# A change to a kernel

A Trainium2 kernel in raw Bass. Each change is traced through the code before it is run; then its result is given, and at the end why.

## The inputs

From the reference program:

~~~python
kernel_name = 'mk_macaron_d1_jaxref_r8_247ae2'
_drawn_inputs = setup_inputs
def setup_inputs(seed: int=0):
    np.random.seed(seed)
    _w = jnp.asarray
    def _L0_attn_setup():
        import jax, jax.numpy as jnp
        import numpy as np
        N_HEAD = 16
        def _phi(x):
            return jax.nn.silu(x) + 1.0
        key = jax.random.key(seed)
        ks = jax.random.split(key, 8)
        B, T, D = (8, 512, 128)
        s = 0.02
        return {'x': jax.random.normal(ks[0], (B, T, D), jnp.float32), 'Wq': jax.random.normal(ks[1], (D, D), jnp.float32) * s, 'bq': jax.random.normal(ks[2], (D,), jnp.float32) * s, 'Wk': jax.random.normal(ks[3], (D, D), jnp.float32) * s, 'Wv': jax.random.normal(ks[4], (D, D), jnp.float32) * s, 'bv': jax.random.normal(ks[5], (D,), jnp.float32) * s, 'Wo': jax.random.normal(ks[6], (D, D), jnp.float32) * s, 'bo': jax.random.normal(ks[7], (D,), jnp.float32) * s}
    _L0_attn_in = _L0_attn_setup()
    def _L0_ffn_setup():
        import jax, jax.numpy as jnp
        import numpy as np
        B, S, H = (2, 256, 128)
        E_ROUTED = 8
        TOP_K = 2
        I = 256
        key = jax.random.key(seed)
        ks = jax.random.split(key, 9)
        s = 0.02
        return {'x': jax.random.normal(ks[0], (B, S, H), dtype=jnp.float32), 'shared_gate': jax.random.normal(ks[1], (I, H), dtype=jnp.float32) * s, 'shared_up': jax.random.normal(ks[2], (I, H), dtype=jnp.float32) * s, 'shared_down': jax.random.normal(ks[3], (H, I), dtype=jnp.float32) * s, 'gate_w': jax.random.normal(ks[4], (E_ROUTED, H, I), dtype=jnp.float32) * s, 'up_w': jax.random.normal(ks[5], (E_ROUTED, H, I), dtype=jnp.float32) * s, 'down_w': jax.random.normal(ks[6], (E_ROUTED, I, H), dtype=jnp.float32) * s, 'router_w': jax.random.normal(ks[7], (E_ROUTED, H), dtype=jnp.float32) * s, 'routing_bias': jnp.zeros((E_ROUTED,), dtype=jnp.float32)}
    _L0_ffn_in = _L0_ffn_setup()
    _d = {'L0_attn_x': _L0_attn_in['x'], 'L0_attn_Wq': _L0_attn_in['Wq'], 'L0_attn_bq': _L0_attn_in['bq'], 'L0_attn_Wk': _L0_attn_in['Wk'], 'L0_attn_Wv': _L0_attn_in['Wv'], 'L0_attn_bv': _L0_attn_in['bv'], 'L0_attn_Wo': _L0_attn_in['Wo'], 'L0_attn_bo': _L0_attn_in['bo'], 'L0_ffn_shared_gate': _L0_ffn_in['shared_gate'], 'L0_ffn_shared_up': _L0_ffn_in['shared_up'], 'L0_ffn_shared_down': _L0_ffn_in['shared_down'], 'L0_ffn_gate_w': _L0_ffn_in['gate_w'], 'L0_ffn_up_w': _L0_ffn_in['up_w'], 'L0_ffn_down_w': _L0_ffn_in['down_w'], 'L0_ffn_router_w': _L0_ffn_in['router_w'], 'L0_ffn_routing_bias': _L0_ffn_in['routing_bias']}
    _x0 = _d['L0_attn_x']
    _d['L0_attn_x'] = jax.random.normal(jax.random.fold_in(jax.random.key(seed), 1), (32, 256, 128), dtype=_x0.dtype)
    del _x0
    return _d
def setup_inputs(seed=0):
    import zlib
    import numpy as np
    out = dict(_drawn_inputs(seed))
    spreads = {'L0_ffn_routing_bias': (0.0, 0.8)}
    factors = {'L0_attn_bq': 22.833,
     'L0_attn_bo': 8.0,
     'L0_ffn_shared_gate': 8.0,
     'L0_ffn_shared_up': 8.0,
     'L0_ffn_shared_down': 8.0,
     'L0_ffn_gate_w': 8.0,
     'L0_ffn_up_w': 8.0,
     'L0_ffn_down_w': 8.0,
     'L0_ffn_router_w': 8.0}
    for name, (base, spread) in spreads.items():
        noise = np.random.default_rng([zlib.crc32(name.encode()), seed]).standard_normal(out[name].shape)
        drawn = base * np.exp(spread * noise) if base else spread * noise
        out[name] = jnp.asarray(drawn.astype(out[name].dtype))
    for name, factor in factors.items():
        out[name] = (out[name] * factor).astype(out[name].dtype)
    return out
~~~

## The kernel

This version passes the check below. Parts that the changes do not touch are left out, as marked.

~~~python
from contextlib import ExitStack
import concourse.bass as bass
from concourse import mybir
F32 = mybir.dt.float32
F32R = mybir.dt.float32r
BF16 = mybir.dt.bfloat16
I32 = mybir.dt.int32
ALU = mybir.AluOpType
ACT = mybir.ActivationFunctionType
AX_X = mybir.AxisListType.X
P = 128
SUB = 4
TT = P * SUB
JS = 2
ROWS = P * JS
EXPERTS = 9
ROUTED = EXPERTS - 1
PICKS = 2
# ... lines 19 to 21 left out
HEADS = 16
HEAD = P // HEADS
# ... lines 24 to 30 stand in the diff
SEND_RING = 6
XT_RING = 4
SEND_TO_RING = 4
TILES = 16
BATCHES = (((0,), (1,)) + tuple((t, t + 1) for t in range(2, TILES, 2)),
           tuple((t,) for t in range(TILES)))
MOST = max(len(b) for b in BATCHES[0]) * SUB
# ... lines 38 to 46 stand in the diff
def norm_calls():
    calls = [[(FFN, 0, t) for t in ts] for ts in ((0,), (1,), (2, 3), (4, 5), (6, 7), (8, 9, 10, 11), (12, 13, 14, 15))]
    groups = [[(ATTN, 1, t) for t in range(t0, t0 + 4)] for t0 in range(0, TILES, 4)]
    calls += [items for items in groups if items[-1][2] < LATE]
    for t in range(TILES):
        calls.append([(FFN, 1, t)])
        calls += [items for items in groups if LATE_TURN.get(items[-1][2]) == t]
    return calls
NORMS = norm_calls()
NORM_OF = {item: (q, i) for q, items in enumerate(NORMS) for i, item in enumerate(items)}
# ... lines 57 to 62 left out
ROUTE_STEPS = 26
LOGITS_READ, MASK_STEP, SAFE_STEP, RECIP_STEP, RANKS_READ = 2, 14, 17, 18, 20
NORM_STEPS, POWER_STEPS = 10, 2
# ... lines 66 to 71 left out
PAD_BLOCKS = 2 * ROUTED - 1
ROUND = 1.5 * 2.0 ** 23
FIRST_SLOTS, COUNTED = 17, 6
# ... lines 75 to 79 left out
                 (2, THEN): (27, 31), (3, THEN): (31, 35), (4, THEN): (35, 39), (5, THEN): (39, 41)})
TWO_BANKS_FROM = 2 * TILES - 2
# ... lines 82 to 93 stand in the diff
def macaron(nc, x_in, w_experts, router_wT, routing_bias, w_attn, bq, bv, bo, out):
    tokens = x_in.shape[0]
    tiles = TILES
    assert tokens == tiles * TT
    slots, entries = SLOTS, FULL_SLOTS + HALF_SLOTS
    assert entries == PICKS * tokens // ROWS + ROUTED - 1
    cells = tiles * ROUTED
    region = tokens + ROWS
# ... lines 102 to 104 left out
    x_rows = nc.dram_tensor("x_rows", (ROUTED * region + (ROUTED - 1) * ROWS, ROW), F32, kind="Internal").ap()
    y_rows = nc.dram_tensor("y_rows", (nobody + PAD_BLOCKS * ROWS, P), F32, kind="Internal").ap()
    y_tiles = y_rows[0:nobody].rearrange("(n w p s) d -> n p w (s d)", w=PICKS, p=P, s=SUB)
    with ExitStack() as ctx:
        def sb(name, shape, dt=F32):
            return ctx.enter_context(nc.sbuf_tensor(name, shape, dt))
        def bank(name):
            return ctx.enter_context(nc.psum_tensor(name, [P, 512], F32))
        def sem(name):
            return ctx.enter_context(nc.semaphore(name))
        def ring(n, name, shape, dt=F32):
            return [sb(f"{name}{i}", shape, dt) for i in range(n)]
        def sems(n, name):
            return [sem(f"{name}{i}") for i in range(n)]
# ... lines 119 to 136 left out
        ident = sb("ident", [P, P])
        before = sb("before", [P, P], BF16)
# ... lines 139 to 141 left out
        widths = (tiles * PICKS * SUB, ROUTED, cells + 3 * ROUTED, 1, ROUTED, PAD_BLOCKS * JS)
        starts = [sum(widths[:i]) for i in range(len(widths))]
        phi_q = two("phi_q", [P, TT])
        counting_i = phi_q[1][:].bitcast(I32)[:, 0:sum(widths)]
# ... lines 146 to 152 stand in the diff
        square = sb("square", [P, WIDEST])
        rstd = two("rstd", [P, WIDEST])
# ... lines 155 to 159 left out
        xn = two("xn", [P, SUB, P])
        xT_hi = ring(XT_RING, "xT_hi", [P, TT], F32R)
# ... lines 162 to 168 stand in the diff
            "p (b j d) -> p b j d", j=JS, d=ROW)
        z_part = sb("z_part", [P, MOST * ROUTED])
        z = sb("z", [P, MOST, ROUTED])
        score_square = sb("score_square", [P, PICKS, MOST])
        score_nudge = sb("score_nudge", [P, PICKS, MOST])
        score_safe = sb("score_safe", [P, PICKS, MOST])
        score_silu = sb("score_silu", [P, PICKS, MOST])
        score_recip = sb("score_recip", [P, PICKS, MOST])
        first_silu = sb("first_silu", [P, 1])
        prob = sb("prob", [P, PICKS, MOST])
# ... lines 179 to 185 left out
        inv_total = sb("inv_total", [P, MOST])
# ... lines 187 to 215 left out
        row_table = sb("row_table", [1, entries], I32)
        w_table = sb("w_table", [1, entries], I32)
        pad_table = sb("pad_table", [1, ROUTED], I32)
        silu_g = two("silu_g", [P, TT])
# ... lines 220 to 230 stand in the diff
        v_sb = [sb("v_sb", [P, SUB, P]), w_raw[0].rearrange("p (s d) -> p s d", s=SUB)]
        mixed_w = [w_raw, [phi_k[0].rearrange("p s d -> p (s d)"), v_sb[0].rearrange("p s d -> p (s d)")]]
# ... lines 233 to 238 left out
        slot_tr = [tr_bank, route_bank]
# ... lines 240 to 246 left out
        x_first, x_some, x_rest = sem("x_first"), sem("x_some"), sem("x_rest")
        router_loaded, attn_loaded, down_loaded = sem("router_loaded"), sem("attn_loaded"), sem("down_loaded")
        w_loaded = sems(2, "w_loaded")
        memsets, consts_ready, counted, pad_ready = sem("memsets"), sem("consts_ready"), sem("counted"), sem("pad_ready")
        counting_ready, cleared, pool_cleared = sem("counting_ready"), sem("cleared"), sem("pool_cleared")
        split_hi, split_lo = sem("split_hi"), sem("split_lo")
        bq_ready, ones_ready, bias_added = sem("bq_ready"), sem("ones_ready"), sem("bias_added")
        stats_done, norm_step, rstd_done = sem("stats_done"), sem("norm_step"), sem("rstd_done")
        xn_done, send_xn_done = sem("xn_done"), sem("send_xn_done")
# ... lines 256 to 262 stand in the diff
        gu_psum, silu_done, h_done = sem("gu_psum"), sem("silu_done"), sem("h_done")
        shared_psum, shared_added = sem("shared_psum"), sem("shared_added")
        rows_loaded, slot_gu_done = sems(ROW_RING, "rows_loaded"), sem("slot_gu_done")
# ... lines 266 to 272 stand in the diff
        first_added, both_added = sem("first_added"), sem("both_added")
        proj_psum = sem("proj_psum")
        q_silu_done, k_silu_done, v_done = sem("q_silu_done"), sem("k_silu_done"), sem("v_done")
        phi_q_done, phi_k_done = sem("phi_q_done"), sem("phi_k_done")
        kv_psum, kv_done, kvo_psum, kvo_done = sem("kv_psum"), sem("kv_done"), sem("kvo_psum"), sem("kvo_done")
        att_psum, x_attended = sem("att_psum"), sem("x_attended")
        stored = sem("stored")
# ... lines 280 to 286 left out
        def sent_count(f, t):
            n = f * tiles + t
            return (n // SEND_RING + 1) * SUB * PICKS * 16 if n >= 0 else 0
        def ring_of(f, t):
            return (f * tiles + t) % SEND_RING
# ... lines 292 to 312 left out
        def batch_no(f, b):
            return f * len(BATCHES[0]) + b
# ... lines 315 to 335 left out
        def y_sent_count(n):
            return (n // OUT_RING + 1) * JS * 16
        def last_slot(f, t):
            full = PICKS * TT // ROWS
            last_tile = BATCHES[f][BATCH_OF[f][t]][-1]
            bound = full * (last_tile + 1) + ROUTED - 2
            if last_tile < COUNTED:
                bound = min(bound + FIRST_SLOTS, full * COUNTED + ROUTED - 2)
            return max(place_of(min(bound, FULL_SLOTS - 1)), MIXED_AT[-1])
        def pick_places(f):
# ... lines 346 to 353 stand in the diff
            return places[f][0][t]
        def first_add(f, t):
            return places[f][1][t]
        def tables_count(f, s):
            return (2 * f + (1 if s < FIRST_SLOTS else 2)) * 32
# ... lines 359 to 362 left out
        def _(sp):
# ... lines 364 to 378 left out
            for e in range(1, EXPERTS):
                wait_count(sp, split_lo, 0 if e == 1 else split_expert(e - 2))
                sp.dma_start(w_raw[e % 2][:], w_experts[e, :, 0:2 * INNER]).then_inc(w_loaded[e % 2], 16)
                if e == 2:
                    sp.wait_ge(pad_ready, 1)
                    sp.dma_start(x_rows[ROUTED * region:].rearrange("(b p j) d -> p b (j d)", p=P, j=JS),
                                 nobody_pad.rearrange("p b j d -> p b (j d)")).then_inc(nobody_region, 16)
            def load_tables(f, first, last):
                sp.wait_ge(table_step, f * TABLE_STEPS + (FIRST_TABLE if first == 0 else TABLE_STEPS))
                for k, table in enumerate((row_table, w_table)):
                    sp.dma_start(table[0:1, first:last], slot_int[first:last, k:k + 1]).then_inc(tables_loaded, 16)
            def load_rows(f, s):
# ... lines 391 to 406 stand in the diff
                if m > 1:
                    sp.wait_ge(slot_u_psum, slot_of(f, MIXED_AT[m - 2]) + 1)
                for j, i in enumerate(half_entries(MIXED_AT[m])):
                    e = sp.value_load(w_table[0:1, i:i + 1], min_val=1, max_val=ROUTED)
                    sp.dma_start(mixed_w[q % 2][j][:], w_experts[bass.ds(e, 1), :, 0:2 * INNER].rearrange("e p n -> p (e n)")
                                 ).then_inc(mixed_w_loaded[q % 2], 16)
            def load_picks(f, t):
                n = f * tiles + t
                wait_count(sp, both_added, n - Y_RING + 1)
                last = slot_of(f, last_slot(f, t))
                for m in range(last - OUT_RING + 1, last + 1):
                    sp.wait_ge(y_sent[m % OUT_RING], y_sent_count(m))
                sp.dma_start(y_in[t % Y_RING], y_tiles[t]).then_inc(y_loaded[t % Y_RING], 16)
            def store_tile(t):
                sp.wait_ge(both_added, tiles + t + 1)
                sp.dma_start(out_view[t], x[:, t, :].rearrange("p (b n) -> p b n", b=2)).then_inc(stored, 16)
# ... lines 423 to 438 stand in the diff
                sp.wait_ge(padded, (f + 1) * ROUTED * 16)
                sp.wait_ge(nobody_region, 16)
                for t in range(tiles - SEND_RING, tiles):
                    sp.wait_ge(sent[ring_of(f, t)], sent_count(f, t))
                loads = [t for t in range(tiles) if load_place(f, t) < slots]
                stores = [t for t in range(tiles) if first_add(f, t) + ROW_RING - 1 < slots] if f else []
# ... lines 445 to 472 left out
        def _(pool):
            pool.iota(part(counting_i, 0), [[TT, PICKS], [PICKS * TT, tiles], [1, SUB]], base=0,
                      channel_multiplier=SUB).then_inc(counted, 1)
            pool.iota(part(counting_i, 1), [[region, ROUTED]], base=0, channel_multiplier=0).then_inc(counted, 1)
            pool.iota(part(counting_i, 2), [[0, tiles + 3], [1, ROUTED]], base=1, channel_multiplier=0).then_inc(counted, 1)
            pool.iota(part(counting_i, 3), [[1, 1]], base=0, channel_multiplier=1).then_inc(counted, 1)
            pool.iota(part(counting_i, 4), [[-1, ROUTED]], base=ROUTED, channel_multiplier=0).then_inc(counted, 1)
            pool.iota(part(counting_i, 5), [[ROWS, PAD_BLOCKS], [1, JS]], base=nobody,
                      channel_multiplier=JS).then_inc(counted, 1)
            pool.memset(ident[:], 0.0).then_inc(memsets, 1)
# ... lines 483 to 499 left out
            pool.memset(nobody_pad, 0.0).then_inc(pool_cleared, 1)
            pool.memset(pad[:], 0.0).then_inc(pool_cleared, 1)
# ... lines 502 to 504 left out
            def deviation(t):
                q = NORM_OF[(FFN, 1, t)][0]
                pool.wait_ge(norm_step, STEPS_BEFORE[q] + 1)
                for kind, f, s in NORMS[q - 2]:
                    if kind == FFN:
                        pool.wait_ge(send_xn_done, f * tiles + s + 1)
                pool.tensor_tensor(rstd[q % 2][:, 0:SUB], var[:], neg_half[:], ALU.pow).then_inc(rstd_done, 1)
            def ffn_tile(f, t):
# ... lines 513 to 519 stand in the diff
                        k = i * SUB + j
                        pool.indirect_dma_start(
                            x_rows, bass.IndirectOffsetOnAxis(ap=send_to[b % SEND_TO_RING][:, w, k:k + 1], axis=0),
                            send[ring_of(f, t)][:, w, j, :], None).then_inc(sent[ring_of(f, t)], 16)
                        if f == 1 and w * SUB + j + 1 == POWER_AFTER and t + LAG_G < tiles:
                            deviation(t + LAG_G)
# ... lines 526 to 536 stand in the diff
                    ffn_tile(f, t)
                for s in range(slots):
                    slot_tile(f, s)
        @block.scalar
        def _(act):
# ... lines 542 to 558 left out
            def normalise(t, subs=range(SUB)):
# ... lines 560 to 563 left out
                wait_count(act, xT_psum, TR[(ATTN, 1, t - 2)] + 1 if t > 1 else 0)
# ... lines 565 to 573 left out
            def send_normalised(f, t):
                item = (FFN, f, t)
                act.wait_ge(norm_step, normalised_after(item))
                wait_count(act, sent[ring_of(f, t)], sent_count(f, t - SEND_RING))
                if f == 1 and t == (RESULTS_TILE - tiles) % SEND_RING:
                    for m in range(slots - OUT_RING, slots):
                        act.wait_ge(y_sent[m % OUT_RING], y_sent_count(m))
# ... lines 581 to 585 left out
            def send_second(f, t):
                k = ring_of(f, t)
                act.wait_ge(send_xn_done, f * tiles + t + 1)
                act.activation(send[k][:, 1, :, 0:P], send[k][:, 0, :, 0:P], ACT.Copy).then_inc(send_copied, 1)
            def route_silu(f, b):
                n = len(BATCHES[f][b]) * SUB
                act.wait_ge(route_step, batch_no(f, b) * ROUTE_STEPS + SAFE_STEP)
# ... lines 593 to 600 left out
            def dispatch():
# ... lines 602 to 635 left out
                for b in range(WRITTEN_OUT, len(BATCHES[f])):
                    ts = BATCHES[f][b]
# ... lines 638 to 663 left out
            def slot_high(f, s):
# ... lines 665 to 667 left out
                act.activation(xT_hi[n % 2][:, 0:ROWS], slot_tr[n % 2][:, 0:ROWS], ACT.Copy).then_inc(slot_hi_done, 1)
            def mixed_copy(f, s):
# ... lines 670 to 674 left out
                act.activation(mixed_xT, slot_tr[n % 2][:, 0:ROWS], ACT.Copy).then_inc(slot_hi_done, 1)
# ... lines 676 to 767 left out
        def _(pe):
# ... lines 769 to 795 left out
            def router(f, t):
# ... lines 797 to 799 left out
                if i == 0 and batch_no(f, b) > 0:
                    pe.wait_ge(route_step, (batch_no(f, b) - 1) * ROUTE_STEPS + (RANKS_READ if f else LOGITS_READ))
# ... lines 802 to 811 left out
            def ranks(f, b):
                n = len(BATCHES[f][b]) * SUB
                mask_ = mask[len(BATCHES[f][b])]
                pe.wait_ge(route_step, batch_no(f, b) * ROUTE_STEPS + MASK_STEP)
# ... lines 816 to 839 left out
            def down_shared(f, t):
# ... lines 841 to 845 left out
                if f == 1:
                    pe.wait_ge(x_attended, min(t + LAG_G + 2, tiles))
# ... lines 848 to 856 left out
            def dispatch():
# ... lines 858 to 883 left out
                for b in range(WRITTEN_OUT, len(BATCHES[f])):
                    ts = BATCHES[f][b]
# ... lines 886 to 896 left out
                    if len(ts) > 1:
                        gate_up_tile(f, ts[1])
                        down_shared(f, ts[0])
                    if len(ahead) > 1:
                        router(f, ahead[1])
            def slot_transpose(f, s):
                n = slot_of(f, s)
                pe.wait_ge(rows_loaded[n % ROW_RING], rows_count(n))
# ... lines 905 to 911 stand in the diff
                par = n % 2
# ... lines 913 to 918 left out
                xs = (xT_hi[par][:, 0:ROWS], xT_lo[par][:, 0:ROWS])
# ... lines 920 to 938 left out
            def slot_down(f, s):
# ... lines 940 to 944 left out
                wait_count(pe, y_out_done, n - 1)
# ... lines 946 to 954 left out
            def slot_stage(f):
                pe.wait_ge(route_step, routed(f))
# ... lines 957 to 1009 left out
            def attend(t):
# ... lines 1011 to 1013 left out
                pe.wait_ge(shared_added, tiles + max(0, t - LAG_G - 1))
# ... lines 1015 to 1018 left out
            def middle():
                for i in range(TURNS.stop):
                    attn, proj, g, tr = 0 <= i < tiles, 0 <= i + 1 < tiles, 0 <= i - LAG_G < tiles, 0 <= i - LAG_T < tiles
                    if i == 0:
                        pe.wait_ge(y_out_done, slots)
# ... lines 1024 to 1056 left out
        def _(dve):
            stats_made = [0]
            stats_at = {}
            def norm_stats(item):
                kind, f, t = item
                q, i = NORM_OF[item]
                if kind == FFN and f == 0 and t in x_waits:
                    dve.wait_ge(*x_waits[t])
                if kind == FFN and f == 1:
                    dve.wait_ge(x_attended, t + 1)
                if kind == ATTN:
                    dve.wait_ge(both_added, t + 1)
                if q > 1 and stats_ring(q) < 2:
                    dve.wait_ge(norm_step, STEPS_BEFORE[q - 1])
                if stats_ring(q) == 2:
                    dve.wait_ge(norm_step, max([STEPS_BEFORE[r + 1] for r in range(q) if stats_ring(r) == 2], default=1))
                for j in range(0, SUB, 2):
                    last = dve.bn_stats(stats[stats_ring(q)][:, i * SUB + j:i * SUB + j + 2, :].rearrange("p b v -> p (b v)"),
                                        x[:, t, j * P:(j + 2) * P].rearrange("p (b d) -> p d b", b=2))
                last.then_inc(stats_done, 1)
                stats_made[0] += 1
                stats_at[item] = stats_made[0]
            def normaliser(q, first, last):
                n = len(NORMS[q]) * SUB
                rstd_, shift_ = rstd[q % 2][:, 0:n], shift[q % 2][:, 0:n]
                if NORMS[q][0][0] == ATTN:
                    k = NORMS[q][0][2] * SUB
                    rstd_, shift_ = attn_rstd[:, k:k + n], attn_shift[:, k:k + n]
                half, y, yy = half_var[:, 0:n], guess[:, 0:n], square[:, 0:n]
                mean, m2 = stats[stats_ring(q)][:, 0:n, 1], stats[stats_ring(q)][:, 0:n, 2]
                for step in range(first, last):
                    if step > 0:
                        dve.wait_ge(norm_step, STEPS_BEFORE[q] + step)
                    if step == 0:
                        dve.wait_ge(stats_done, max(stats_at[item] for item in NORMS[q]))
                        op = dve.tensor_scalar(half, m2, 0.5 / P, 0.5 * EPS, ALU.mult, ALU.add)
                    if step == 1:
                        op = dve.tensor_scalar(y.bitcast(I32), half.bitcast(I32), -0.5, HALF_RSQRT_MAGIC, ALU.mult, ALU.add)
                    if step == 2:
                        op = dve.tensor_tensor(yy, y, y, ALU.mult)
                    if step in (3, 7):
                        op = dve.tensor_tensor(yy, yy, half, ALU.mult)
                    if step == 4:
                        op = dve.scalar_tensor_tensor(out=yy, in0=yy, scalar=CUBIC, in1=yy, op0=ALU.subtract, op1=ALU.mult)
                    if step == 5:
                        op = dve.scalar_tensor_tensor(out=y, in0=yy, scalar=1.25, in1=y, op0=ALU.add, op1=ALU.mult)
                    if step == 6:
                        op = dve.scalar_tensor_tensor(out=yy, in0=y, scalar=-3.375, in1=y, op0=ALU.mult, op1=ALU.mult)
                    if step == 8:
                        for kind, f, t in NORMS[q - 2] if q > 1 else ():
                            if kind == FFN:
                                dve.wait_ge(send_xn_done, f * tiles + t + 1)
                        op = dve.scalar_tensor_tensor(out=rstd_, in0=yy, scalar=2.25, in1=y, op0=ALU.add, op1=ALU.mult)
                    if step == 9:
                        op = dve.scalar_tensor_tensor(out=shift_, in0=mean, scalar=-1.0, in1=rstd_,
                                                      op0=ALU.mult, op1=ALU.mult)
                    op.then_inc(norm_step, 1)
            def variance(t):
                q = NORM_OF[(FFN, 1, t)][0]
                dve.wait_ge(stats_done, stats_at[(FFN, 1, t)])
                wait_count(dve, rstd_done, t - LAG_G)
                dve.tensor_scalar(var[:], stats[q % 2][:, 0:SUB, 2], 1.0 / P, EPS, ALU.mult, ALU.add).then_inc(norm_step, 1)
            def shift_rows(t):
                q = NORM_OF[(FFN, 1, t)][0]
                dve.wait_ge(rstd_done, t - LAG_G + 1)
# ... lines 1122 to 1147 left out
            def route(f, b, first, last):
                ts = BATCHES[f][b]
# ... lines 1150 to 1157 left out
                def picks(a):
                    return a[:, :, 0:n]
# ... lines 1160 to 1166 left out
                for step in range(first, last):
                    if plain and step == 0:
                        dve.wait_ge(logits_psum, batch_no(f, b) + 1)
                        dve.tensor_tensor(grid(z), logits[:, :, 0:ROUTED], by_expert(bias_b[:]), ALU.add
                                          ).then_inc(route_step, LOGITS_READ)
                    if plain and step < LOGITS_READ:
                        continue
                    if step > 0:
                        dve.wait_ge(route_step, base + step)
                    if step == 0:
                        dve.wait_ge(logits_psum, batch_no(f, b) + 1)
# ... lines 1178 to 1206 left out
                    if step == 18:
                        dve.wait_ge(ranks_psum, batch_no(f, b) + 1)
# ... lines 1209 to 1217 left out
                    if step == 21:
                        for t in BATCHES[f][b - SEND_TO_RING] if b >= SEND_TO_RING else ():
                            dve.wait_ge(sent[ring_of(f, t)], sent_count(f, t))
                        op = dve.tensor_reduce(send_to[b % SEND_TO_RING][:, :, 0:n], pick_place[:, :, 0:n, :], AX_X, ALU.max)
                    if step == 22:
                        dve.wait_ge(score_silu_done, batch_no(f, b) + 1)
                        op = dve.tensor_tensor(picks(prob), picks(score_silu), picks(score_recip), ALU.mult)
                    if step == 23:
                        op = dve.tensor_tensor(total[:, 0:n], prob[:, 0, 0:n], prob[:, 1, 0:n], ALU.add)
# ... lines 1227 to 1242 stand in the diff
                        dve.wait_ge(mixed_ready, k)
                    if k == 0:
                        op = dve.tensor_scalar(is_half[:], slot_number, float(FULL_SLOTS), None, ALU.is_ge)
                    if k == 1:
                        op = dve.tensor_scalar(is_later[:], slot_number, float(FIRST_SLOTS), None, ALU.is_ge)
# ... lines 1248 to 1267 left out
            def first_table(f, first, last):
# ... lines 1269 to 1272 left out
                for k in range(first, last):
                    if k == 0:
                        dve.wait_ge(route_step, batch_no(f, nb) * ROUTE_STEPS)
# ... lines 1276 to 1333 left out
            def whole_table(f, first, last):
# ... lines 1335 to 1341 left out
                for k in range(first, last):
                    if k == 0:
                        dve.wait_ge(route_step, routed(f))
# ... lines 1345 to 1456 left out
            def add_pick(f, t, w):
                n = f * tiles + t
                if w == 0:
                    dve.wait_ge(y_loaded[t % Y_RING], (n // Y_RING + 1) * 16)
                else:
                    dve.wait_ge(first_added, n + 1)
                dve.tensor_tensor(x_tile(t), y_in[t % Y_RING][:, w, :], x_tile(t), ALU.add).then_inc((first_added, both_added)[w], 1)
# ... lines 1464 to 1466 left out
            def dispatch():
# ... lines 1468 to 1470 left out
                norm(1)
# ... lines 1472 to 1489 stand in the diff
                multiply_tile(f, 2)
# ... lines 1491 to 1499 left out
                for b in range(WRITTEN_OUT, len(BATCHES[f])):
                    ts = BATCHES[f][b]
                    ahead = BATCHES[f][b + 1] if b + 1 < len(BATCHES[f]) else ()
                    route(f, b, 0, MASK_STEP)
                    if ahead:
                        low((FFN, f, ahead[0]))
# ... lines 1506 to 1512 stand in the diff
                        first_table(f, 0, FIRST_STEPS)
# ... lines 1514 to 1518 left out
                    if b + 2 < len(BATCHES[f]) and NORM_OF[(FFN, f, BATCHES[f][b + 2][0])][1] == 0:
                        norm(NORM_OF[(FFN, f, BATCHES[f][b + 2][0])][0])
# ... lines 1521 to 1534 left out
            def slot_low(f, s):
# ... lines 1536 to 1539 left out
                dve.tensor_tensor(xT_lo[n % 2][:, 0:ROWS], slot_tr[n % 2][:, 0:ROWS],
                                  xT_hi[n % 2][:, 0:ROWS].bitcast(F32), ALU.subtract).then_inc(slot_lo_done, 1)
            def slot_multiply(f, s):
# ... lines 1543 to 1545 left out
                dve.wait_ge(slot_u_psum, n + 1)
                wait_count(dve, slot_y_psum, n - 1)
# ... lines 1548 to 1559 stand in the diff
            def slot_stage(f):
                slot_low(f, 0)
                for s in range(slots):
# ... lines 1563 to 1572 left out
                    for t in range(LATE if f == 0 else tiles):
                        if first_add(f, t) == s:
# ... lines 1575 to 1588 stand in the diff
                slot_results(f, slots - 1)
                if f == 0:
# ... lines 1591 to 1593 left out
            def value(t, h_):
# ... lines 1595 to 1597 left out
                dve.tensor_tensor(v_sb[t % 2][:, 2 * h_:2 * h_ + 2, :],
                                  proj_bank(t, h_)[:].rearrange("p (j n) -> p j n", j=2)[:, :, P:2 * P],
                                  bv_b[:].unsqueeze(1).to_broadcast([P, 2, P]), ALU.add).then_inc(v_done, 1)
            def normalise_rows(t):
# ... lines 1602 to 1604 left out
                dve.wait_ge(xT_psum, TR[(ATTN, 1, t - 2)] + 1)
# ... lines 1606 to 1609 left out
            def mask_heads(t):
                dve.wait_ge(kv_psum, t + 1)
                wait_count(dve, kvo_psum, t)
                dve.tensor_tensor(kv_sb[:], kv_bank.rearrange("p (b d) -> p b d", b=2),
                                  head_mask[:].unsqueeze(1).to_broadcast([P, 2, P]), ALU.mult).then_inc(kv_done, 1)
# ... lines 1615 to 1626 left out
            def constants():
                dve.wait_ge(counted, 6)
# ... lines 1629 to 1645 stand in the diff
                for i in TURNS:
                    attn, proj, g, tr = 0 <= i < tiles, 0 <= i + 1 < tiles, 0 <= i - LAG_G < tiles, 0 <= i - LAG_T < tiles
# ... lines 1648 to 1652 left out
                        value(i + 1, 0)
                    for t in late:
# ... lines 1655 to 1661 stand in the diff
                        if i - LAG_G == tiles - 1:
                            table_piece(1, "last tile")
                    if 0 < i + 1 < tiles:
                        value(i + 1, 1)
                    for t in late:
                        add_pick(0, t, 1)
                        norm_stats((ATTN, 1, t))
# ... lines 1669 to 1728 left out
~~~

## The check

Each version is built for the chip and then run in the instruction-level simulator with its race detector on. The run must end, and the outputs must be finite and agree with the reference within bounds. A version can fail by a data race, a semaphore race, a deadlock, NaN or inf, wrong values, a read of memory that it has not written, or a refusal by the build. The simulator fills memory that was never written with NaN and refuses most reads of bytes that still belong to an earlier tile. The race detector takes semaphore waits and drains, with what follows from them, as order. Queue order serves between TensorE's matmuls and transposes, except in the row-tile case below; on another engine it does not order a compute instruction's write after an earlier compute instruction's read, whatever the distance. It also counts as data races, when nothing orders them, two engines on one PSUM bank and 32-partition quadrant, reads included; two matmuls from different row tiles of one tiling mode into one bank and quadrant; and two Pool instructions in which different Q7 cores both read or both write the same 16 partitions, the cores being counted from each operand's start partition. A wait on an engine's compute instruction covers its earlier compute instructions. Most reads of SBUF or PSUM bytes last written under another tensor's name are refused, padding included.

## Change 1, to the kernel above

~~~diff
--- before.py
+++ after.py
@@ -24,7 +24,7 @@
 EPS = 1e-5
 SCALE = float(HEAD) ** -0.25
 Y_RING = 2
-ROW_RING = 6
+ROW_RING, ROWS_FIRST = 12, 6
 OUT_RING = 12
 NUMBER, WEIGHT = P, P + 1
 ROW = P + 2
@@ -38,9 +38,10 @@
 BATCH_OF = [[b for b, ts in enumerate(bs) for _ in ts] for bs in BATCHES]
 FFN, ATTN = "ffn", "attention"
 LAG_T, LAG_G = 1, 2
-LEAVE = (15, 8)
-ADD_LEAVE, BETWEEN = (12, 8), (3, 2)
+ADD_LEAVE, BETWEEN = (11, 8), (3, 2)
+AFTER_ADD = (6, ROW_RING)
 LATE = 8
+NORM_PIECE = {3: 2, 7: 4}
 BY_VECTOR = (2, 3)
 LATE_TURN = {t: t - LATE for t in range(LATE, TILES)}
 TURNS = range(-2, TILES + LAG_G + 1)
@@ -82,12 +83,12 @@
 FULL_SLOTS, HALF_SLOTS = 65, 6
 WARM_UP = 18
 WRITTEN_OUT = 3
-NORMALISE_FROM = 56
+NORMALISE_FROM = 58
 MIXED_AT = (19, 23, 27)
 SLOTS = FULL_SLOTS + len(MIXED_AT)
 MIXED_WEIGHTS_AFTER = (17, 20, 25)
 FIRST_TABLE = 16
-ROWS_TILE, RESULTS_TILE = 10, 12
+RESULTS_TILE = 12
 def wait_count(eng, sem, value):
     if value > 0:
         eng.wait_ge(sem, value)
@@ -146,7 +147,7 @@
         counting = sb("counting", [P, sum(widths)])
         def part(a, i):
             return a[:, starts[i]:starts[i] + widths[i]]
-        region_start, cell_expert, slot_number, falling, nobody_numbers = [part(counting, i) for i in range(1, 6)]
+        region_start, cell_expert, slot_number, falling = [part(counting, i) for i in range(1, 5)]
         stats = ring(3, "stats", [P, WIDEST, 3])
         half_var = sb("half_var", [P, WIDEST])
         guess = sb("guess", [P, WIDEST])
@@ -162,7 +163,8 @@
         xT_lo = ring(XT_RING, "xT_lo", [P, TT], F32R)
         send = ring(SEND_RING, "send", [P, PICKS, SUB, ROW])
         send_to = ring(SEND_TO_RING, "send_to", [P, PICKS, MOST], I32)
-        number_weight = sb("number_weight", [P, PICKS, tiles * SUB, 2])
+        number = sb("number", [P, PICKS, tiles * SUB], I32)
+        rows = ring(ROW_RING, "rows", [P, JS, ROW])
         pad = sb("pad", [P, ROUTED, JS, ROW])
         y_pair = sb("y_pair", [P, 2, PICKS, TT])
         nobody_pad = y_pair.rearrange("p i w n -> p (i w n)")[:, 0:(PAD_BLOCKS - ROUTED) * JS * ROW].rearrange(
@@ -220,11 +222,8 @@
         h = [two(f"h{i}_", [P, TT]) for i in range(2)]
         def send_pairs(f, t):
             return send[(f * tiles + t) % SEND_RING].rearrange("p w s d -> p (w s) d")
-        rows = [[send_pairs(f, ROWS_TILE + i // 4)[:, JS * (i % 4):JS * (i % 4 + 1), :] for i in range(ROW_RING)]
-                for f in range(2)]
         def result_rows(f, s):
             return send_pairs(f, RESULTS_TILE + s % OUT_RING // 4)[:, JS * (s % 4):JS * (s % 4 + 1), 0:P]
-        y_to = ring(OUT_RING, "y_to", [P, JS], I32)
         y_in = [y_pair[:, i] for i in range(Y_RING)]
         mixed_xT = phi_q[0][:, 0:ROWS]
         phi_k = [sb("phi_k", [P, SUB, P]), w_raw[1].rearrange("p (s d) -> p s d", s=SUB)]
@@ -256,7 +255,7 @@
         xT_psum, xT_hi_done, xT_lo_done = sem("xT_psum"), sem("xT_hi_done"), sem("xT_lo_done")
         logits_psum, route_step, score_silu_done = sem("logits_psum"), sem("route_step"), sem("score_silu_done")
         ranks_psum, send_copied, filled_reset = sem("ranks_psum"), sem("send_copied"), sem("filled_reset")
-        numbers_ready, row_tail_done = sem("numbers_ready"), sem("row_tail_done")
+        numbers_ready, row_numbered = sem("numbers_ready"), sem("row_numbered")
         cells_ready, tables_loaded = sem("cells_ready"), sem("tables_loaded")
         sent = sems(SEND_RING, "sent")
         table_step, padded, nobody_region = sem("table_step"), sem("padded"), sem("nobody_region")
@@ -266,7 +265,7 @@
         slot_xT_psum, slot_hi_done, slot_lo_done = sem("slot_xT_psum"), sem("slot_hi_done"), sem("slot_lo_done")
         slot_g_psum, slot_u_psum = sem("slot_g_psum"), sem("slot_u_psum")
         slot_silu_done, slot_h_done, slot_y_psum = sem("slot_silu_done"), sem("slot_h_done"), sem("slot_y_psum")
-        y_to_done, y_out_done = sem("y_to_done"), sem("y_out_done")
+        y_out_done = sem("y_out_done")
         mixed_w_loaded, mixed_ready = sems(2, "mixed_w_loaded"), sem("mixed_ready")
         y_sent = sems(OUT_RING, "y_sent")
         y_loaded = sems(Y_RING, "y_loaded")
@@ -346,8 +345,8 @@
             loads, adds = [], []
             for t in range(tiles):
                 adds.append(max(last_slot(f, t) + ADD_LEAVE[f], adds[t - 1] + BETWEEN[f] if t else 0,
-                                adds[t - Y_RING] + ROW_RING - 1 if t >= Y_RING else 0))
-                loads.append(adds[t] + LEAVE[f] - ADD_LEAVE[f])
+                                adds[t - Y_RING] + 5 if t >= Y_RING else 0))
+                loads.append(max(last_slot(f, t) + ROW_RING + 1, adds[t - Y_RING] + AFTER_ADD[f] if t >= Y_RING else 0))
             return loads, adds
         places = [pick_places(f) for f in range(2)]
         def load_place(f, t):
@@ -391,16 +390,16 @@
                 n = slot_of(f, s)
                 most = ROUTED * region + (ROUTED - 2) * ROWS
                 if mixed(n):
-                    wait_count(sp, y_out_done, n - ROW_RING + 1)
+                    wait_count(sp, y_sent[n % OUT_RING], y_sent_count(n - OUT_RING))
                     for j, i in enumerate(half_entries(s)):
                         row = sp.value_load(row_table[0:1, i:i + 1], min_val=0, max_val=most)
-                        sp.dma_start(rows[f][n % ROW_RING][:, j, :], x_rows[bass.ds(row, P)]
+                        sp.dma_start(rows[n % ROW_RING][:, j, :], x_rows[bass.ds(row, P)]
                                      ).then_inc(rows_loaded[n % ROW_RING], 16)
                 else:
                     i = entry(s)
                     row = sp.value_load(row_table[0:1, i:i + 1], min_val=0, max_val=most)
-                    wait_count(sp, y_out_done, n - ROW_RING + 1)
-                    sp.dma_start(rows[f][n % ROW_RING], x_rows[bass.ds(row, ROWS)].rearrange("(p j) d -> p j d", j=JS)
+                    wait_count(sp, y_sent[n % OUT_RING], y_sent_count(n - OUT_RING))
+                    sp.dma_start(rows[n % ROW_RING][:], x_rows[bass.ds(row, ROWS)].rearrange("(p j) d -> p j d", j=JS)
                                  ).then_inc(rows_loaded[n % ROW_RING], 16)
             def load_mixed_weights(f, m):
                 q = f * len(MIXED_AT) + m
@@ -423,16 +422,16 @@
             for f in range(2):
                 load_tables(f, 0, FIRST_SLOTS)
                 sp.wait_ge(tables_loaded, tables_count(f, 0))
-                for t in range(ROWS_TILE + 2):
+                for t in range(BATCHES[f][BATCH_OF[f][COUNTED - 1]][-1] + 1):
                     sp.wait_ge(sent[ring_of(f, t)], sent_count(f, t))
-                for s in range(ROW_RING):
+                for s in range(ROWS_FIRST):
                     load_rows(f, s)
                 sp.wait_ge(table_step, f * TABLE_STEPS + FIRST_STEPS + 1)
                 for e in range(ROUTED):
                     end = sp.value_load(pad_table[0:1, e:e + 1], min_val=e * region, max_val=(e + 1) * region - ROWS)
                     sp.dma_start(x_rows[bass.ds(end, ROWS)].rearrange("(p j) d -> p j d", j=JS),
                                  pad[:, e]).then_inc(padded, 16)
-                for s in range(ROW_RING, FIRST_SLOTS):
+                for s in range(ROWS_FIRST, FIRST_SLOTS):
                     load_rows(f, s)
                 load_tables(f, FIRST_SLOTS, entries)
                 sp.wait_ge(tables_loaded, tables_count(f, FIRST_SLOTS))
@@ -513,7 +512,7 @@
                 b = BATCH_OF[f][t]
                 i = t - BATCHES[f][b][0]
                 pool.wait_ge(route_step, (batch_no(f, b) + 1) * ROUTE_STEPS)
-                pool.wait_ge(row_tail_done, f * tiles + t + 1)
+                pool.wait_ge(row_numbered, f * tiles + t + 1)
                 pool.wait_ge(send_copied, f * tiles + t + 1)
                 for w in range(PICKS):
                     for j in range(SUB):
@@ -526,11 +525,10 @@
             def slot_tile(f, s):
                 n = slot_of(f, s)
                 k = n % OUT_RING
-                pool.wait_ge(y_to_done, n + 1)
                 pool.wait_ge(y_out_done, n + 1)
                 for j in range(JS):
                     pool.indirect_dma_start(
-                        y_rows, bass.IndirectOffsetOnAxis(ap=y_to[k][:, j:j + 1], axis=0),
+                        y_rows, bass.IndirectOffsetOnAxis(ap=rows[k][:, j, NUMBER:NUMBER + 1].bitcast(I32), axis=0),
                         result_rows(f, s)[:, j, :], None).then_inc(y_sent[k], 16)
             for f in range(2):
                 for t in range(tiles):
@@ -905,7 +903,7 @@
                 wait_count(pe, slot_hi_done, n - 1)
                 wait_count(pe, slot_lo_done, full_before(n - 1) if n > 1 else 0)
                 for j in range(JS):
-                    last = pe.transpose(slot_tr[n % 2][:, j * P:(j + 1) * P], rows[f][n % ROW_RING][:, j, 0:P], ident[:])
+                    last = pe.transpose(slot_tr[n % 2][:, j * P:(j + 1) * P], rows[n % ROW_RING][:, j, 0:P], ident[:])
                 last.then_inc(slot_xT_psum, 1)
             def slot_gate_up(f, s):
                 n = slot_of(f, s)
@@ -1227,16 +1225,18 @@
                     if step == 24:
                         op = dve.reciprocal(inv_total[:, 0:n], total[:, 0:n])
                     if step == 25:
-                        op = dve.scalar_tensor_tensor(
-                            out=number_weight[:, :, ts[0] * SUB:ts[0] * SUB + n, 1], in0=picks(prob), scalar=0.5,
-                            in1=inv_total[:, 0:n].unsqueeze(1).to_broadcast([P, PICKS, n]), op0=ALU.mult, op1=ALU.mult)
+                        for i, t in enumerate(ts):
+                            wait_count(dve, sent[ring_of(f, t)], sent_count(f, t - SEND_RING))
+                            op = dve.scalar_tensor_tensor(
+                                out=send[ring_of(f, t)][:, :, :, WEIGHT], in0=prob[:, :, i * SUB:(i + 1) * SUB], scalar=0.5,
+                                in1=inv_total[:, i * SUB:(i + 1) * SUB].unsqueeze(1).to_broadcast([P, PICKS, SUB]),
+                                op0=ALU.mult, op1=ALU.mult)
                     op.then_inc(route_step, 1)
-            def row_tails(f, b):
-                dve.wait_ge(route_step, (batch_no(f, b) + 1) * ROUTE_STEPS)
+            def row_numbers(f, b):
                 for t in BATCHES[f][b]:
                     wait_count(dve, sent[ring_of(f, t)], sent_count(f, t - SEND_RING))
-                    dve.tensor_copy(send[ring_of(f, t)][:, :, :, NUMBER:NUMBER + 2], number_weight[:, :, t * SUB:(t + 1) * SUB, :]
-                                    ).then_inc(row_tail_done, 1)
+                    dve.tensor_copy(send[ring_of(f, t)][:, :, :, NUMBER].bitcast(I32), number[:, :, t * SUB:(t + 1) * SUB]
+                                    ).then_inc(row_numbered, 1)
             def mixed_constants():
                 for k in range(9):
                     if k > 0:
@@ -1472,18 +1472,18 @@
                 low((FFN, f, 0))
                 route(f, 0, 0, ROUTE_STEPS)
                 dve.wait_ge(numbers_ready, 1)
-                row_tails(f, 0)
+                row_numbers(f, 0)
                 low((FFN, f, 1))
                 split_low(0)
                 norm(2)
                 route(f, 1, 0, MASK_STEP)
                 low((FFN, f, 2))
                 route(f, 1, MASK_STEP, ROUTE_STEPS)
-                row_tails(f, 1)
+                row_numbers(f, 1)
                 low((FFN, f, 3))
                 multiply_tile(f, 0)
                 route(f, 2, 0, ROUTE_STEPS)
-                row_tails(f, 2)
+                row_numbers(f, 2)
                 multiply_tile(f, 1)
                 norm(3)
                 add_shared(f, 0)
@@ -1506,7 +1506,7 @@
                     if b > WRITTEN_OUT:
                         multiply_tile(f, ts[0])
                     route(f, b, MASK_STEP, ROUTE_STEPS)
-                    row_tails(f, b)
+                    row_numbers(f, b)
                     if b == WRITTEN_OUT:
                         multiply_tile(f, ts[0])
                     if ts[0] == COUNTED:
@@ -1548,12 +1548,11 @@
                 dve.tensor_tensor(h[par][0][:], silu_g[par][:], u_bank[par][:], ALU.mult).then_inc(slot_h_done, 1)
             def slot_results(f, s):
                 n = slot_of(f, s)
-                k, row = n % OUT_RING, rows[f][n % ROW_RING]
+                k, row = n % OUT_RING, rows[n % ROW_RING]
                 dve.wait_ge(rows_loaded[n % ROW_RING], rows_count(n))
                 wait_count(dve, y_sent[k], y_sent_count(n - OUT_RING))
                 if s < OUT_RING and s % 4 == 0:
                     dve.wait_ge(sent[ring_of(f, RESULTS_TILE + s // 4)], sent_count(f, RESULTS_TILE + s // 4))
-                dve.tensor_copy(y_to[k][:], row[:, :, NUMBER]).then_inc(y_to_done, 1)
                 dve.wait_ge(slot_y_psum, n + 1)
                 dve.tensor_tensor(result_rows(f, s), y_bank[n % 2][:, 0:ROWS].rearrange("p (j d) -> p j d", j=JS),
                                   row[:, :, WEIGHT:WEIGHT + 1].to_broadcast([P, JS, P]), ALU.mult).then_inc(y_out_done, 1)
@@ -1575,14 +1574,11 @@
                             add_pick(f, t, 0)
                         if first_add(f, t) + 1 == s:
                             add_pick(f, t, 1)
-                            if f == 0:
-                                norm_stats((ATTN, 1, t))
-                        q, i = NORM_OF[(ATTN, 1, t)]
-                        if f == 0 and i == len(NORMS[q]) - 1:
-                            if first_add(f, t) + 2 == s:
-                                normaliser(q, 0, NORM_STEPS // 2)
-                            if first_add(f, t) + 3 == s:
-                                normaliser(q, NORM_STEPS // 2, NORM_STEPS)
+                        if f == 0 and first_add(f, t) + 2 == s:
+                            norm_stats((ATTN, 1, t))
+                        step = NORM_PIECE.get(t, 0) * (s - first_add(f, t) - 3)
+                        if f == 0 and t in NORM_PIECE and 0 <= step < NORM_STEPS:
+                            normaliser(NORM_OF[(ATTN, 1, t)][0], step, min(step + NORM_PIECE[t], NORM_STEPS))
                 slot_results(f, slots - 2)
                 if f == 0:
                     value(0, 0)
@@ -1629,17 +1625,16 @@
                 dve.tensor_copy(counting[:], counting_i).then_inc(counting_ready, 1)
                 dve.wait_ge(counting_ready, 1)
                 dve.wait_ge(cleared, 1)
-                dve.tensor_copy(number_weight[:, :, :, 0], part(counting, 0).rearrange("p (w n) -> p w n", w=PICKS)
-                                ).then_inc(numbers_ready, 1)
+                dve.tensor_copy(number.rearrange("p w n -> p (w n)"), part(counting_i, 0)).then_inc(numbers_ready, 1)
                 dve.tensor_copy(filled[:, 0, :], region_start).then_inc(filled_reset, 1)
                 dve.wait_ge(split_hi, SPLIT_ROUTER)
                 dve.tensor_tensor(router_lo, router_raw[:], router_hi.bitcast(F32),
                                   ALU.subtract).then_inc(split_lo, 1)
             def padding_constants():
                 dve.wait_ge(pool_cleared, 5)
-                unused = nobody_numbers.rearrange("p (b j) -> p b j", j=JS)
-                dve.tensor_copy(nobody_pad[:, :, :, NUMBER], unused[:, ROUTED:])
-                dve.tensor_copy(pad[:, :, :, NUMBER], unused[:, 0:ROUTED]).then_inc(pad_ready, 1)
+                unused = part(counting_i, 5).rearrange("p (b j) -> p b j", j=JS)
+                dve.tensor_copy(nobody_pad[:, :, :, NUMBER].bitcast(I32), unused[:, ROUTED:])
+                dve.tensor_copy(pad[:, :, :, NUMBER].bitcast(I32), unused[:, 0:ROUTED]).then_inc(pad_ready, 1)
                 dve.memset(passed[:, 0:1], 1.0).then_inc(cells_ready, 1)
                 dve.tensor_copy(cell_value[:, 1, :], cell_expert[:, 0:cells + 2 * ROUTED + 1]).then_inc(cells_ready, 1)
             def middle():
@@ -1655,7 +1650,7 @@
                         add_pick(0, t, 0)
                     if g:
                         route(1, i - LAG_G, RECIP_STEP, ROUTE_STEPS)
-                        row_tails(1, i - LAG_G)
+                        row_numbers(1, i - LAG_G)
                         if i - LAG_G == tiles - 1:
                             whole_table(1, 0, 1)
                         multiply(tiles + i - LAG_G, 0)
~~~

### Trace

**Step 1. Hunks in order.**
- Constants: `ROW_RING` 6→12, `ROWS_FIRST` 6, `ADD_LEAVE` (11, 8), `AFTER_ADD` (6, 12), `NORM_PIECE`, `NORMALISE_FROM` 56→58. `LEAVE` and `ROWS_TILE` go.
- Buffers: `number_weight` and `y_to` go; `number` (I32) and a separate 12-deep `rows` arrive. `nobody_numbers` goes.
- Semaphores: `row_tail_done` becomes `row_numbered`; `y_to_done` goes; `rows_loaded` has 12 members.
- `pick_places`: separate formula for loads.
- SP: `load_rows` waits on `y_sent`; first loads follow tiles 0..5; the first group is `ROWS_FIRST`.
- Pool: offsets come from `rows[k]` bits. PE: `rows` loses index `f`.
- DVE: step 25 writes `WEIGHT` into `send`; `row_numbers` writes `NUMBER`; `slot_results` loses its copy; normaliser pieces move; constants are copied as integers.

**Step 2. Who writes `rows` and who reads it?** Slot n uses `rows[n % 12]`. Readers are the PE transpose, DVE's `row[:, :, WEIGHT:WEIGHT + 1]`, and Pool's offset operand. The overwrite by n+12 follows `wait_count(sp, y_sent[n % OUT_RING], y_sent_count(n - OUT_RING))`. For n=0..11, `y_sent_count` is (-1+1)*32=0, so no wait is needed. For n=12 it is 32, both scatters of slot 0. For n=68 (f=1, s=0), ring 8, it is the count of slot 56: 160. For n=135, ring 3, it is that of 123: 352. The scatter follows `y_out_done`, which follows the DVE multiply, which follows `slot_y_psum` and thus the transpose. All three readers are closed by the one wait.

**Step 3. Do the two ring indices agree?** Pool uses `k = n % OUT_RING` on a ring of `ROW_RING`; both are 12. Pool has no direct wait on `rows_loaded`, but `pool.wait_ge(y_out_done, n + 1)` follows DVE's `dve.wait_ge(rows_loaded[n % ROW_RING], rows_count(n))`. The body of `rows_count` is left out, so its use of the ring size is not visible. Result buffers still use s%12 and their own waits.

**Step 4. Are the number bits right?** `iota` writes int32; `number` is [P, 2, 64], 128 values copied from `part(counting_i, 0)`, width 16*2*4=128. The Vector engine computes in fp32, exact below 2^24; the numbers are near 16384 plus the padding blocks. `row_numbers` copies [P, 2, 4] into int32 views with step 130. Send, load and scatter DMAs move bytes unchanged, since both sides are F32. Engines that treat rows as floats touch `0:P` (`send_second`, transpose) or WEIGHT. Padding rows get int32 numbers as well, in `pad` and `nobody_pad`, from parts [0:8] and [8:15]. No float-encoded number remains beside the new integer reading. The offset operand is [P, 1] I32 as before.

**Step 5. Is `part(counting_i, 5)` still intact in `padding_constants`?** It lives in `phi_q[1]`, columns 297..326 of 512, written under that tensor's name and behind `counted` 6. Printed lines use `phi_q[0]` as `mixed_xT`, not `phi_q[1]`. The place of the call and any other alias of `phi_q[1]` before it are left out.

**Step 6. Step 25 writes `send` directly: ordering and waits.** For a pair such as (4, 5) there are two operations with one increment on the last, which covers the first. Slices [P, 2, 4] match `prob` and `inv_total`. The wait is `sent_count(f, t - SEND_RING)`: t=0..5 gives 0; t=6 gives 128 on ring 0; f=1, t=0 gives n=10, ring 4, 256, which matches tile 10. `row_tails` made the same wait immediately after, with nothing between, so DVE does not block earlier relative to other needed work. `result_rows` occupies `0:P`; WEIGHT is column 129, NUMBER 128, so bytes do not overlap. Pool waits for `route_step` and `row_numbered`, covering both columns. `row_numbers` drops its wait on `route_step`, but it no longer reads a routed value; `numbers_ready` is awaited before the first call.

**Step 7. Are first loads after tiles 0..5 early for the data?** The first table has 17 slots; six tiles give 6*1024/256=24 blocks, less at most 7 partial ones, 17 full. The bound is `BATCHES[f][BATCH_OF[f][5]][-1] + 1` = 6 for both layers. `sent[0]` at 128 can only be tile 0, as tile 6 waits for that count before refilling. Later tiles' scatters hit other rows. Padding writes start behind each expert's last row, at `end` from `pad_table`, outside full blocks.

**Step 8. Can SP and DVE block each other over picks?** The bodies of `place_of` and part of the loops are left out; with three mixed slots before it, full slot 30 is taken at place 33. Layer 0: last slots 30, 33, 33, 33, 33, 33, 41, 41; adds 41, 44, 47, 50, 53, 56, 59, 62; loads 43, 46, 47, 50, 53, 56, 59, 62; tile 8 loads at 65. DVE at 41 waits for a load behind `load_rows(43)`, which needs slot 31 scattered, finished long before. So L ≤ A+2 is harmless; the limit is near A+10.
Layer 1: adds 38, 41, 43, 46, 48, 51, 53, 56, 58, 61; loads 43, 46, 50, 53, 55, 58, 60, 63, 65, 68. Tile 2: DVE stands at 43, SP must pass `load_rows(50)`, needing slot 38. The results of 38 precede. Tile 9 loads after the loop, needing slot 55 for row 67, while DVE stands at 61. `load_picks` also needs tile t-2's add, always at an earlier place. No cycle.

**Step 9. Stores.** The filter is `first_add + 11 < 68`, tiles 0..7; tile 7 at 67 waits for the add at 57, whose picks load at 63. Remaining loads 9.. and stores 8.. are in left-out lines; their interleaving cannot be seen. Loads outnumber stores by one instead of two.

**Step 10. Norm pieces.** Tile 3: A=50, s=53..57, steps 0, 2, 4, 6, 8. Tile 7: A=62, s=65, 66, 67 with [0,4), [4,8), [8,10): complete at the last slot 67. Statistics of tile 7 come at 64, before. Statistics for tile 4 at 55 overlap the running call 7, but use call 8; the ring wait is on `STEPS_BEFORE[q - 1]`, already reached when call 7 started. Calls stay monotone in `norm_step`. Could Scalar at 58 wait for something DVE produces later? Call 7 ends in DVE's 57, and its slot work needs Scalar's earlier places; the exact Scalar lines are left out.

**Step 11. Space and semaphores.** `rows` adds 12*1040=12480 bytes per partition, `number` 512, less 1024 and the small `y_to`. The total cannot be formed. Semaphores grow by six and lose one, against the 256 on the core, of which some are reserved.

**Step 12. Weighing.** No printed line gives a fault. The riskiest new access is Pool's offset read from `rows[k]`, with its reuse by SP, closed by the `y_sent[n % OUT_RING]` wait. Remaining doubt lies in unseen aliases of `phi_q[1]`, the store tail, and space. The forecast is that the version passes.

Verdict before the run: it passes the check (chance of passing: 80 in 100).

### Result

The version passed the check.

## Why change 1 passed

A near version failed with a data race:

~~~text
RaceCondition: Single-core race (core 0)
WRITE(send4) without proper synchronization with prior op READ(send4) that updates y_sent0 to 176, but this WRITE only waited on y_sent0 >= 160.
Prior Instruction I-4022 :  PL DMACopy out=[dt.float32@y_rows_set:[[128, 20224], [1, 128]]] in=[dt.float32@send0_set:[[1040, 128], [1, 128]], dt.int32@send4_set+128:[[1040, 128], [1, 1]], R[Pool_last_index_4020]] queue=qPoolDynamic mode=Copy oob_is_err=True cce_op=AluOpType.bypass single_packet=False ant_dge_precooked=False  update:S[y_sent0]+=16
[cut]
~~~

From that version to this one (the hunks that bear on the fault; 6 others are left out):

~~~diff
--- before.py
+++ after.py
@@ -165,5 +165,5 @@
         send_to = ring(SEND_TO_RING, "send_to", [P, PICKS, MOST], I32)
         number = sb("number", [P, PICKS, tiles * SUB], I32)
-        rows_more = sb("rows_more", [P, ROW_RING // 3, JS, ROW])
+        rows = ring(ROW_RING, "rows", [P, JS, ROW])
         pad = sb("pad", [P, ROUTED, JS, ROW])
         y_pair = sb("y_pair", [P, 2, PICKS, TT])
@@ -223,7 +223,4 @@
         def send_pairs(f, t):
             return send[(f * tiles + t) % SEND_RING].rearrange("p w s d -> p (w s) d")
-        rows = [[rows_more[:, i - 8] if i >= 8 else
-                 send_pairs(f, ROWS_TILE + i // 4)[:, JS * (i % 4):JS * (i % 4 + 1), :] for i in range(ROW_RING)]
-                for f in range(2)]
         def result_rows(f, s):
             return send_pairs(f, RESULTS_TILE + s % OUT_RING // 4)[:, JS * (s % 4):JS * (s % 4 + 1), 0:P]
@@ -532,5 +529,5 @@
                 for j in range(JS):
                     pool.indirect_dma_start(
-                        y_rows, bass.IndirectOffsetOnAxis(ap=rows[f][k][:, j, NUMBER:NUMBER + 1].bitcast(I32), axis=0),
+                        y_rows, bass.IndirectOffsetOnAxis(ap=rows[k][:, j, NUMBER:NUMBER + 1].bitcast(I32), axis=0),
                         result_rows(f, s)[:, j, :], None).then_inc(y_sent[k], 16)
             for f in range(2):
~~~

Pool now takes its scatter offsets straight from the loaded rows: `ap=rows[k][:, j, NUMBER:NUMBER + 1].bitcast(I32)`. That read lasts until the scatter finishes, later than the PE and DVE reads of the row.

The easiest break is a new writer of those bytes. Here `rows = ring(ROW_RING, "rows", [P, JS, ROW])` has its own memory. Its only printed writer is SP's `load_rows`, held by `wait_count(sp, y_sent[n % OUT_RING], y_sent_count(n - OUT_RING))`.

In the near version, rows 0 to 7 of the ring lay in send tiles. For layer 0, `rows[0][0]` was in `send4`, since 10 % 6 = 4. Slot 60 uses ring 0; its first scatter raises `y_sent0` to 5*32+16 = 176, and it reads offsets at `send4_set+128`. Layer 1's tile 0 also uses ring (16+0) % 6 = 4, so it is the likely writer; the message cuts it off. A wait on 160 matches `slot_results` for slot 60, which waits for slot 48. The printed `y_sent` drain in `send_normalised` comes only at t = 2.

Before the change, DVE copied the numbers into `y_to`, so Pool's slot scatter never read the row's memory. The deciding rule, from the check and the message, is that a write from a compute engine or another DMA ring needs a wait or an explicit drain, with what follows from it, covering the DMA's read.

On a chip. No chip run of this version is shown, and a pass in the simulator leaves that open.

The trace in hindsight. The forecast was right. Step 2 decided it: one `y_sent` wait covers the PE, DVE and Pool readers of `rows`. It called the buffer separate in step 1, but never asked what the separation prevents, namely a layer 1 tile overwriting offsets still being read. Checked against the code, the recounted adds, loads, ring numbers, wait values and columns hold. Steps 3, 5, 8, 9 and 10 met left-out lines: `rows_count`, aliases of `phi_q[1]`, `place_of`, the store tail and the Scalar code. The pass settles those doubts, and space, for this build and simulator run.

To carry over. When a DMA's offset operand is moved from a private copy to the loaded buffer itself, list every later writer of that memory, including the next layer's ring reuse, and require a wait on the DMA's completion before each that the DMA's own ring does not order after its read.
